# A change to a kernel

A Trainium2 kernel in Tile for eight cores. Each change is traced through the code before it is run; then its result is given, and at the end why.

## The inputs

From the reference program:

~~~python
kernel_name = 'mk_decoder_preln_d1_seqx_r4_251c52'
~~~

The reference program's inputs, by name, type and shape, before any split over the cores:

~~~text
x: bfloat16 [4, 1024, 256]
ctx_1024: bfloat16 [4, 77, 256]
L0_attn_qkv_w: bfloat16 [768, 256]
L0_attn_qkv_b: bfloat16 [768]
L0_attn_proj_w: bfloat16 [256, 256]
L0_attn_proj_b: bfloat16 [256]
L0_xattn_Wk: bfloat16 [256, 256]
L0_xattn_Wv: bfloat16 [256, 256]
L0_xattn_bv: bfloat16 [256]
L0_xattn_Wq: bfloat16 [256, 256]
L0_xattn_bq: bfloat16 [256]
L0_xattn_Wo: bfloat16 [256, 256]
L0_xattn_bo: bfloat16 [256]
L0_ffn_norm_weight: bfloat16 [256]
L0_ffn_router_w: bfloat16 [8, 256]
L0_ffn_router_b: bfloat16 [8]
L0_ffn_fc1_w: bfloat16 [8, 1024, 256]
L0_ffn_fc1_b: bfloat16 [8, 1024]
L0_ffn_fc2_w: bfloat16 [8, 256, 1024]
L0_ffn_fc2_b: bfloat16 [8, 256]
~~~

## The kernel

This version passes the check below. Parts that the changes do not touch are left out, as marked.

~~~python
import numpy as np
import ml_dtypes
import concourse.bass as bass
import concourse.tile as tile
from contextlib import ExitStack
from concourse import mybir
F32 = mybir.dt.float32
BF = mybir.dt.bfloat16
FH = mybir.dt.float16
AF = mybir.ActivationFunctionType
OP = mybir.AluOpType
AX = mybir.AxisListType
# ... lines 13 to 20 stand in the diff
    return {
        "x": (b, None, None),
        "ctx_1024": (b, None, None),
# ... lines 24 to 26 left out
def _tables():
    inv = (1.0 / np.float32(10000.0) ** (np.arange(0, 16, 2, dtype=np.float32) / np.float32(16))).astype(np.float32)
    fr = np.arange(1024).astype(np.float32)[:, None] * inv[None, :]
    emb = np.concatenate([fr, fr], -1)
    sgn = np.where(np.arange(16) % 2 == 0, -1.0, 1.0).astype(np.float32)
    cos = np.cos(emb)
# ... lines 33 to 37 left out
    for half in range(2):
        a, b = half * 512 + own, (1 - half) * 512 + oth
        res.append(np.concatenate([np.tile(m[i].T, (8, 1)) for i in (a, b) for m in (cos, sin)], 1))
    return np.ascontiguousarray(np.stack(res).astype(np.float16))
def _u16(a, dt):
    return np.ascontiguousarray(np.asarray(a).astype(dt)).view(np.uint16)
def kernel(tc: tile.TileContext, ins: dict, outs: list) -> None:
# ... lines 45 to 48 left out
    with ExitStack() as es:
        cpool = es.enter_context(tc.sbuf_pool(name="consts", bufs=1))
        wpool = es.enter_context(tc.sbuf_pool(name="work", bufs=2))
        epool = es.enter_context(tc.sbuf_pool(name="exps", bufs=3))
        ps1 = es.enter_context(ExitStack())
        pp = ps1.enter_context(tc.psum_pool(name="ps", bufs=2))
        pq = ps1.enter_context(tc.psum_pool(name="pq", bufs=1))
        nc.scalar.preload_act_table_set("natural_log_exp_and_others")
        def bank3(name, shape, dt):
            return pp.tile(shape, dt, name=name, tag="S")
        def bank1(name, shape, dt, tag):
            return pq.tile(shape, dt, name=name, tag=tag)
        idx = np.arange(128)
        perm = np.zeros((128, 128))
        perm[idx ^ 1, idx] = 1.0
        me = ((idx // 16) % 2 == 0).astype(np.float32)[:, None]
        ce = np.concatenate([_u16(np.eye(128), bf), _u16(perm, bf), _u16(np.eye(128), np.float16),
# ... lines 66 to 83 stand in the diff
        pid = nc.sync.partition_id()
        half = pid % 2
# ... lines 86 to 88 left out
        xo = x_d[0, bass.ds(half * 512, 512), :].rearrange("(a S t) d -> S a (t d)", a=16, S=8)
        nc.sync.dma_start(out=x_sb[:, 0:4, :].rearrange("p t d -> p (t d)"), in_=xo)
        wq_sb = cpool.tile([128, 6, 256], BF, name="wq_sb", tag="tH")
        nc.sync.dma_start(out=wq_sb[:], in_=ins["L0_attn_qkv_w"][:, :].rearrange("(i p) d -> p i d", p=128))
        tab = cpool.tile([128, 4, 512], FH, name="tab")
# ... lines 94 to 100 left out
        I_bf, P_bf, I_h = cet[:, 0:128], cet[:, 128:256], cet[:, 256:384].bitcast(FH)
# ... lines 102 to 105 left out
        for hh in range(2):
            nc.sync.dma_start(out=vrow[2 * hh:2 * hh + 2, :, 0:16],
                              in_=qb[512 + 128 * hh:640 + 128 * hh].rearrange("(j q d) -> q j d", j=4, q=2))
        wp_sb = cpool.tile([128, 2, 256], BF, name="wp_sb")
        nc.sync.dma_start(out=wp_sb[:], in_=ins["L0_attn_proj_w"][:, :].rearrange("(i p) d -> p i d", p=128))
        pb_b = cpool.tile([128, 256], BF, name="pb_b")
        nc.sync.dma_start(out=pb_b[:], in_=ins["L0_attn_proj_b"][:].unsqueeze(0).to_broadcast([128, 256]))
        w1_sb = cpool.tile([128, 8, 256], BF, name="w1_sb", tag="tC")
        nc.sync.dma_start(out=w1_sb[:], in_=ins["L0_ffn_fc1_w"][0, :, :].rearrange("(i p) d -> p i d", p=128))
        w2_sb = cpool.tile([128, 2, 1024], BF, name="w2_sb", tag="tD")
        nc.sync.dma_start(out=w2_sb[:], in_=ins["L0_ffn_fc2_w"][0, :, :].rearrange("(i p) d -> p i d", p=128))
        clt = cpool.tile([128, NCL], BF, name="clt")
        nc.sync.dma_start(out=clt[:], in_=cl_d[:, :])
        o = 0
# ... lines 120 to 130 stand in the diff
        for n in ("Wk", "Wv", "Wq", "Wo"):
            xw[n] = cpool.tile([128, 2, 257], BF, name="x" + n)
            nc.sync.dma_start(out=xw[n][:, :, 0:256], in_=ins["L0_xattn_" + n][:, :].rearrange("(i p) d -> p i d", p=128))
        xrow = cpool.tile([2, 2, 128], BF, name="xrow")
        nc.sync.dma_start(out=xrow[0:1], in_=ins["L0_xattn_bq"][:].unsqueeze(0).rearrange("a (i p) -> a i p", p=128))
        nc.sync.dma_start(out=xrow[1:2], in_=ins["L0_xattn_bv"][:].unsqueeze(0).rearrange("a (i p) -> a i p", p=128))
        bo_row = cpool.tile([1, 256], BF, name="bo_row")
        nc.sync.dma_start(out=bo_row[:], in_=ins["L0_xattn_bo"][:].unsqueeze(0))
        nw_row = cpool.tile([2, 128], BF, name="nw_row")
# ... lines 140 to 145 stand in the diff
        nc.sync.dma_start(out=b1_sb[:], in_=ins["L0_ffn_fc1_b"][:, :].rearrange("e (f p) -> (e f) p", p=128))
        b2_sb = cpool.tile([8, 256], BF, name="b2_sb")
        nc.sync.dma_start(out=b2_sb[:], in_=ins["L0_ffn_fc2_b"][:, :])
# ... lines 149 to 165 left out
        order.enter_context(tc.manual_schedule(engines={mybir.EngineType.PE}))
# ... lines 167 to 182 left out
        for dh in range(2):
# ... lines 184 to 205 left out
        def ln_stats(src, dst):
            st = wpool.tile([128, 6], F32, name="bnst")
            nc.vector.bn_stats(out=st[:], in_=src)
            nc.vector.bn_aggr(out=dst, in_=st[:])
# ... lines 210 to 219 left out
        def ln1_t(hb):
            if hb == 0:
                pt = bank3("pxt", [128, 2, 512], FH)
            else:
                pt = bank1("pxt1", [128, 2, 512], FH, "O")
# ... lines 225 to 232 left out
        def rope_a(which, hh, ti, tag="M"):
# ... lines 234 to 238 left out
            t1 = wpool.tile([128, 512], FH, name="t1")
            nc.vector.scalar_tensor_tensor(out=t1[:], in0=a[:], scalar=bcol[:, bi:bi + 1], in1=tab[:, 2 * ti, :], op0=OP.add, op1=OP.mult)
            rst[which, hh, ti] = t1
        def rope_b(which, hh, ti, early=False, tag="M"):
            col, bi = (0, hh) if which == "q" else (256, 2 + hh)
            c0 = col + 128 * hh
            t1 = rst[which, hh, ti]
            r = bank1("pr2", [128, 512], F32, tag)
            for dh in range(2):
                nc.tensor.matmul(r[:], lhsT=WR[:, dh, c0:c0 + 128], rhs=xT[ti][:, dh, :], start=(dh == 0), stop=(dh == 1))
            t2 = wpool.tile([128, 512], FH, name="t2")
            if early:
                rb = wpool.tile([128, 512], FH, name="rb")
                nc.scalar.activation(rb[:], r[:], AF.Identity, bias=bcol[:, 4 + bi:5 + bi])
                nc.vector.tensor_tensor(out=t2[:], in0=rb[:], in1=tab[:, 2 * ti + 1, :], op=OP.mult)
            else:
                nc.vector.scalar_tensor_tensor(out=t2[:], in0=r[:], scalar=bcol[:, 4 + bi:5 + bi], in1=tab[:, 2 * ti + 1, :], op0=OP.add, op1=OP.mult)
            if which == "q":
# ... lines 257 to 267 stand in the diff
            pv = bank1("pv", [128, 2, 256], F32, tag)
            for k in range(2):
                kt = kt2 * 2 + k
                for dh in range(2):
                    nc.tensor.matmul(pv[:, k, :], lhsT=xT[kt // 4][:, dh, (kt % 4) * 128:(kt % 4 + 1) * 128], rhs=WT[:, dh, 512:768],
                                     start=(dh == 0), stop=(dh == 1))
            dst, src = vaug[:, kt2 * 2:kt2 * 2 + 2, :, 0:16], pv[:].rearrange("p k (h d) -> p k h d", d=16)
            if eng is nc.scalar:
                nc.scalar.copy(dst, src)
            else:
                nc.vector.tensor_copy(dst, src)
# ... lines 279 to 285 left out
        AT = [[cpool.tile([128, 256], BF, name=f"AT{qc}{qd}") for qd in range(4)] for qc in range(2)]
# ... lines 287 to 299 left out
        def emit_pv(g, e):
            done = []
            for k in range(2):
                for u, (qc, hh, par, kp, j) in enumerate(groups[g]):
                    kt = 2 * kp + k
                    qd = 2 * hh + par
# ... lines 306 to 310 left out
                    if kt == 7 and j == 3:
                        done.append((qc, qd))
            for qc, qd in done:
                finish_quad(qc, qd)
        def finish_quad(qc, qd):
            ot = wpool.tile([128, 8, 32], F32, name="ot")
            nc.vector.transpose(ot[:].rearrange("p a b -> p (a b)"), ohalf[0][:, qd % 2, :])
            rr = rall[qc][:, qd, :]
            nc.vector.reciprocal(rr, ot[:, :, 16])
            an = anorm[qd % 2]
            nc.vector.tensor_tensor(out=an[:, :, 0:16], in0=ot[:, :, 0:16], in1=rr.unsqueeze(2).to_broadcast([128, 8, 16]), op=OP.mult)
# ... lines 322 to 328 stand in the diff
                for qd in range(4):
                    hh, par = qd // 2, qd % 2
                    src = wp_sb[:, f, 128 * hh:128 * hh + 128].rearrange("p (j q d) -> p j q d", q=2, d=16)[:, :, par, :]
                    nc.gpsimd.tensor_copy(wpad[:, f, qd, :, 0:16], src)
        def side_wp1(f):
            p = bank1("pwp", [128, 4, 128], BF, "M")
            for qd in range(4):
                nc.tensor.transpose(p[:, qd, :], wpad[:, f, qd, :, :].rearrange("p a b -> p (a b)"), I_bf)
            nc.vector.tensor_copy(WPT[:, :, f * 128:(f + 1) * 128], p[:])
        xst = {}
        def side_x012():
# ... lines 340 to 348 left out
            ctxT = cpool.tile([128, 2, 77], BF, name="ctxT")
            nc.vector.tensor_copy(ctxT[:], p[:, 8:164].rearrange("p (a b) -> p a b", a=2)[:, :, 0:77])
# ... lines 351 to 354 left out
            xst["cols"], xst["ctxT"], xst["woT"] = cols, ctxT, woT
            xst["B"] = cpool.tile([128, 2, 257], FH, name="Bm")
            xst["CT"] = cpool.tile([128, 2, 256], FH, name="CT")
        def side_x3(m):
# ... lines 359 to 365 stand in the diff
            for m in range(2):
# ... lines 367 to 378 stand in the diff
        def side_x5():
            p = bank1("px5", [128, 2, 256], F32, "M")
            for m in range(2):
                for e in range(2):
                    nc.tensor.matmul(p[:, m, :], lhsT=xw["Wv"][:, e, m * 128:(m + 1) * 128], rhs=xst["woT"][:, e, :], start=(e == 0), stop=(e == 1))
            nc.vector.tensor_copy(xst["CT"][:], p[:])
        def side_x7():
            p = bank1("px7", [77, 256], F32, "M")
            for k in range(2):
                nc.tensor.matmul(p[:], lhsT=xst["ctxT"][:, k, :], rhs=xst["CT"][:, k, :], start=(k == 0), stop=False)
            nc.tensor.matmul(p[:], lhsT=ONE_h[0:1, 0:77], rhs=xst["brow"][:], start=False, stop=True)
# ... lines 390 to 394 left out
        def side_w1(q4):
            p = bank1("pw1", [128, 4, 128], BF, "M")
            dh, fq = q4 // 2, q4 % 2
# ... lines 398 to 400 left out
        def side_w2(q4):
            p = bank1("pw2", [128, 2, 256], BF, "M")
            for k in range(2):
                f = q4 * 2 + k
                for h in range(2):
                    nc.tensor.transpose(p[:, k, h * 128:(h + 1) * 128], w2_sb[:, h, f * 128:(f + 1) * 128], I_bf)
            nc.vector.tensor_copy(mine2[:, q4 * 2:q4 * 2 + 2, :], p[:])
        def exchange(dst, src, **pat):
            with tc.collective(replica_groups=GROUPS, shared_outs=[dst], sems=1) as cc:
                (recv,) = cc.sems
                inc = cc.remote_dma_broadcast_einops(dst, src, remote_sem=recv, **pat)
                cc.wait_inc(recv, inc, acquire=[dst])
# ... lines 413 to 426 stand in the diff
            p = bank1("pvb", [128, 4], BF, "M")
            nc.tensor.transpose(p[:], vrow[:].rearrange("p a b -> p (a b)"), I_bf[0:4, 0:4])
            vcol = cpool.tile([128, 4], BF, name="vcol")
            nc.vector.tensor_copy(vcol[:], p[:])
            xst["vcol"] = vcol
        def side_vb1():
            p = bank1("pvb2", [128, 256], F32, "M")
            for qd in range(4):
                nc.tensor.matmul(p[:], lhsT=xst["vcol"][:, qd:qd + 1].to_broadcast([128, 128]), rhs=WPT[:, qd, :], start=(qd == 0), stop=(qd == 3))
            pbe = cpool.tile([128, 256], F32, name="pbe")
# ... lines 437 to 490 stand in the diff
        def t_et(qc):
            pe = bank1("pet", [77, 256], FH, "M")
            for k in range(2):
                nc.tensor.transpose(pe[:, k * 128:(k + 1) * 128], st["es", qc][:, k, :], I_h)
            esT = cpool.tile([77, 256], FH, name=f"esT{qc}")
# ... lines 496 to 537 stand in the diff
            ex = cpool.tile([128, 2, 8], F32, name=f"ex{qc}")
            nc.scalar.activation(ex[:], lg[:], AF.Exp)
# ... lines 540 to 555 stand in the diff
            0: [lambda: proj_v(2, nc.vector)], 1: [lambda: proj_v(3, nc.vector)], 2: [side_wt1],
            3: [lambda: rope_a("q", 1, 0)], 4: [lambda: rope_b("q", 1, 0), side_wp0],
            5: [lambda: rope_a("k", 1, 0)], 6: [lambda: rope_b("k", 1, 0)],
            7: [lambda: rope_a("k", 1, 1)], 8: [lambda: rope_b("k", 1, 1)],
            9: [lambda: side_w1(0)], 10: [lambda: side_w1(1)], 11: [lambda: side_w1(2)], 12: [lambda: side_w1(3), ex1],
# ... lines 561 to 569 stand in the diff
        proj_v(0, nc.scalar, "M")
        ln1_t(1)
        proj_v(1, nc.scalar, "M")
        rope_a("k", 0, 1, "M")
        rope_b("k", 0, 1, True, "O")
        for g in range(len(groups)):
            n = len(groups[g])
            e = epool.tile([128, 3, 2, 256], BF, name="e")
            nc.scalar.activation(e[:, 0:n, :, :], stiles[g][:, 0:n, :, :], AF.Exp, bias=-SHIFT, scale=0.25)
# ... lines 579 to 583 left out
                emit_pv(g, e)
            for f in side.pop(g, []):
# ... lines 586 to 637 stand in the diff
            for k in range(t):
                nc.tensor.matmul(ppos[:, t, :], lhsT=ONE_bf, rhs=M[:, k, :], start=False, stop=(k == t - 1))
        pos1 = cpool.tile([128, 4, 8], F32, name="pos1")
        nc.vector.scalar_tensor_tensor(out=pos1[:], in0=ppos[:], scalar=1.0, in1=M[:], op0=OP.add, op1=OP.mult)
        sel = cpool.tile([128, 4, 8, CAP], FH, name="sel", tag="tI")
        selw = cpool.tile([128, 4, 8, CAP], FH, name="selw", tag="tH")
# ... lines 644 to 652 stand in the diff
        nc.vector.tensor_reduce(out=gs[:], in_=gm[:], axis=AX.X, op=OP.add)
        nc.vector.tensor_scalar(out=gs[:], in0=gs[:], scalar1=1e-9, scalar2=None, op0=OP.max)
# ... lines 655 to 672 stand in the diff
        wgtT = cpool.tile([8, 4, 128], BF, name="wgtT")
        nc.vector.tensor_copy(wgtT[:], pwt[:])
        Y = cpool.tile([CAP, 8, 256], FH, name="Y", tag="tA")
        accs = [None, None]
        def ffn_h(e):
            ph = ph_pool.tile([128, 2, 512], F32, name="ph")
# ... lines 679 to 685 stand in the diff
            H = wpool.tile([128, 8, CAP], BF, name="H")
            nc.scalar.activation(H[:], hb[:], AF.Gelu)
            return H
        def ffn_y(e, H):
# ... lines 690 to 703 stand in the diff
                accs[1] = pm("acc1", [128, 2, 256], F32, "C")
                for a in accs:
                    nc.tensor.matmul(a[:].rearrange("p a b -> p (a b)"), lhsT=ONE_bf[0:1, :], rhs=zrow[:], start=True, stop=False)
                for t in range(4):
                    nc.tensor.matmul(accs[t // 2][:, t % 2, :], lhsT=wgtT[:, t, :], rhs=b2_sb[:], start=False, stop=False)
            for t in range(4):
                nc.tensor.matmul(accs[t // 2][:, t % 2, :], lhsT=selT[:, t, e, :], rhs=Y[:, e, :], start=False, stop=(e == 7 and t % 2 == 1))
# ... lines 711 to 718 stand in the diff
                if e >= 2:
                    combine(e - 2)
# ... lines 721 to 723 left out
        combine(7)
        fin = cpool.tile([128, 4, 256], BF, name="fin", tag="tC")
# ... lines 726 to 732 stand in the diff
                cc.wait_inc(cc.sems[t], inc, acquire=[allf[t][:]])
        for t in range(4):
            nc.sync.dma_start(out=ov[:, :, t, :], in_=allf[t][:])
~~~

## The check

Each version is built for the chip and then run in the instruction-level simulator with its race detector on. The run must end, and the outputs must be finite and agree with the reference within bounds. A version can fail by a data race, a semaphore race, a deadlock, NaN or inf, wrong values, a read of memory that it has not written, or a refusal by the build. The simulator fills memory that was never written with NaN and refuses most reads of bytes that still belong to an earlier tile. Tile gives a tile its slot at its first write; tiles of one tag take their slots in the order in which the code first writes them, while other ready work may be reordered; a deadlock over slots is found when the kernel is built.

## Change 1, to the kernel above

~~~diff
--- before.py
+++ after.py
@@ -13,8 +13,9 @@
 GROUPS = [list(range(8))]
 CAP = 96
 SHIFT = 64.0
-NIT = 6
-LSPAN = 32.0
+NIT = 5
+T1 = [-32.0, -24.0, -16.0, -12.0, -9.0, -7.0, -6.0, -5.0, -4.25, -3.5, -3.0, -2.5, -2.0, -1.5, -1.0, -0.5]
+XW = 272
 def input_shard_spec():
     b = ("core_a", "core_b")
     e = ("core_a", "core_b", "hbm")
@@ -66,18 +67,21 @@
                              _u16(me, np.float32), _u16(1 - me, np.float32)], 1)
         NCE = ce.shape[1]
         ce_d = nc.inline_tensor(ce.view(bf), name="const_early")
-        steps = [LSPAN * 16.0 ** -(k + 1) for k in range(NIT)]
-        offs = np.stack([(idx // 8) * st for st in steps], 1)
-        ck = np.zeros((128, NIT))
-        for k in range(NIT - 1):
-            ck[:, k] = -steps[k] + offs[:, k + 1]
-        thr0 = -LSPAN + offs[:, 0:1]
-        strow = np.concatenate([np.full((128, 16), st) for st in steps], 1)
+        t1 = np.array(T1)
+        wid = np.append(t1[1:], 0.0) - t1
+        thr0 = t1[idx // 8][:, None]
+        d_lo = np.append(0.0, t1[1:] - t1[:-1])
+        d_w = np.append(0.0, wid[1:] - wid[:-1])
+        offs = np.stack([(idx // 8) * 16.0 ** -k for k in range(1, NIT)], 1)
+        ck = np.stack([-16.0 ** -k + (offs[:, k] if k < NIT - 1 else 0.0 * idx) for k in range(1, NIT)], 1)
+        strow = np.concatenate([np.tile(np.concatenate([d_lo, d_w])[None, :], (128, 1))] +
+                               [np.full((128, 16), 16.0 ** -k) for k in range(1, NIT)], 1)
+        mth = (idx[:, None] // 8 == np.arange(16)[None, :]).astype(np.float32)
         cl = np.concatenate([
             _u16(np.ones((128, 128)), bf), _u16(idx[:, None] < idx[None, :], bf), _u16(np.ones((128, 128)), np.float16),
             _u16(np.tile(np.arange(1, CAP + 1)[None, :], (128, 1)), np.float16),
-            _u16(idx[:, None] // 8 == np.arange(16)[None, :], np.float16),
-            _u16(thr0, np.float32), _u16(ck, np.float32), _u16(strow, np.float32), _u16(np.eye(128), np.float32)], 1)
+            _u16(mth, np.float16), _u16(-0.5 * mth, np.float16),
+            _u16(thr0, np.float32), _u16(offs[:, 0:1], np.float32), _u16(ck, np.float32), _u16(strow, np.float32), _u16(np.eye(128), np.float32)], 1)
         NCL = cl.shape[1]
         cl_d = nc.inline_tensor(cl.view(bf), name="const_late")
         tab_d = nc.inline_tensor(_tables(), name="rope_tab")
@@ -120,11 +124,11 @@
         ONE_bf, U_bf, ONE_h = clt[:, 0:128], clt[:, 128:256], clt[:, 256:384].bitcast(FH)
         IOTA = clt[:, 384:384 + CAP].bitcast(FH)
         o = 384 + CAP
-        MTH = clt[:, o:o + 16].bitcast(FH)
-        clf = clt[:, o + 16:].bitcast(F32)
-        THR0, CK = clf[:, 0:1], clf[:, 1:1 + NIT]
-        STROW = clf[:, 1 + NIT:1 + NIT + 16 * NIT]
-        I_f = clf[:, 1 + 17 * NIT:1 + 17 * NIT + 128]
+        MTH, MTHN = clt[:, o:o + 16].bitcast(FH), clt[:, o + 16:o + 32].bitcast(FH)
+        clf = clt[:, o + 32:].bitcast(F32)
+        THR0, OFF1, CK = clf[:, 0:1], clf[:, 1:2], clf[:, 2:1 + NIT]
+        STROW = clf[:, 1 + NIT:1 + NIT + 16 * (NIT + 1)]
+        I_f = clf[:, 1 + NIT + 16 * (NIT + 1):1 + NIT + 16 * (NIT + 1) + 128]
         ctx_sb = cpool.tile([77, 256], BF, name="ctx_sb")
         nc.sync.dma_start(out=ctx_sb[:], in_=ins["ctx_1024"][0, :, :])
         xw = {}
@@ -140,6 +144,8 @@
         nc.sync.dma_start(out=nw_row[:], in_=ins["L0_ffn_norm_weight"][:].rearrange("(i p) -> i p", p=128))
         rw_sb = cpool.tile([8, 256], BF, name="rw_sb")
         nc.sync.dma_start(out=rw_sb[:], in_=ins["L0_ffn_router_w"][:, :])
+        nw8 = cpool.tile([8, 256], BF, name="nw8")
+        nc.sync.dma_start(out=nw8[:], in_=ins["L0_ffn_norm_weight"][:].unsqueeze(0).to_broadcast([8, 256]))
         rb_b = cpool.tile([128, 8], BF, name="rb_b")
         nc.sync.dma_start(out=rb_b[:], in_=ins["L0_ffn_router_b"][:].unsqueeze(0).to_broadcast([128, 8]))
         b1_sb = cpool.tile([64, 128], BF, name="b1_sb")
@@ -257,11 +263,11 @@
                 qr = wpool.tile([128, 512], FH, name="qr")
                 nc.vector.tensor_tensor(out=qr[:], in0=t1[:], in1=t2[:], op=OP.add)
                 for par in range(2):
-                    q = cpool.tile([128, 512], FH, name=f"q{hh}{par}")
+                    q = cpool.tile([128, 512], FH, name=f"q{hh}{par}", tag=f"tQ{hh}{par}")
                     (nc.vector if par == 0 else nc.gpsimd).tensor_scalar(out=q[:], in0=qr[:], scalar1=(ME if par == 0 else MO), scalar2=None, op0=OP.mult)
                     Qm[(hh, par)] = q
             else:
-                k = cpool.tile([128, 512], FH, name=f"k{hh}{ti}")
+                k = cpool.tile([128, 512], FH, name=f"k{hh}{ti}", tag=f"tK{hh}{ti}")
                 nc.vector.tensor_tensor(out=k[:], in0=t1[:], in1=t2[:], op=OP.add)
                 KT[(hh, ti)] = k
         def proj_v(kt2, eng, tag="M"):
@@ -322,7 +328,7 @@
             nc.vector.transpose(AT[qc][qd][:], an[:].rearrange("p a b -> p (a b)"))
         WPT = cpool.tile([128, 4, 256], BF, name="WPT")
         G = cpool.tile([128, 2, 77], FH, name="G")
-        Grow = cpool.tile([1, 77], FH, name="Grow")
+        Growb = cpool.tile([128, 77], F32, name="Growb")
         VO = cpool.tile([77, 256], FH, name="VO")
         def side_wp0():
             for f in range(2):
@@ -359,7 +365,11 @@
             p = bank1("px3", [128, 257], F32, "M")
             for e in range(2):
                 nc.tensor.matmul(p[:], lhsT=xw["Wk"][:, e, m * 128:(m + 1) * 128], rhs=xw["Wq"][:, e, :], start=(e == 0), stop=(e == 1))
-            nc.vector.tensor_copy(xst["B"][:, m, :], p[:])
+            bm = cpool.tile([128, 1], F32, name=f"bm{m}")
+            nc.vector.tensor_reduce(out=bm[:], in_=p[:, 0:256], axis=AX.X, op=OP.add)
+            nc.vector.tensor_scalar(out=bm[:], in0=bm[:], scalar1=1.0 / 256.0, scalar2=None, op0=OP.mult)
+            nc.vector.tensor_scalar(out=xst["B"][:, m, 0:256], in0=p[:, 0:256], scalar1=bm[:], scalar2=None, op0=OP.subtract)
+            nc.vector.tensor_copy(xst["B"][:, m, 256:257], p[:, 256:257])
         def side_x4():
             B, ctxT = xst["B"], xst["ctxT"]
             p = bank1("px4", [128, 512], F32, "M")
@@ -367,12 +377,12 @@
                 for k in range(2):
                     nc.tensor.matmul(p[:, m * 77:m * 77 + 77], lhsT=B[:, k, m * 128:(m + 1) * 128], rhs=ctxT[:, k, :], start=(k == 0), stop=(k == 1))
             for k in range(2):
-                nc.tensor.matmul(p[0:1, 154:231], lhsT=B[:, k, 256:257], rhs=ctxT[:, k, :], start=(k == 0), stop=(k == 1))
+                nc.tensor.matmul(p[:, 154:231], lhsT=B[:, k, 256:257].to_broadcast([128, 128]), rhs=ctxT[:, k, :], start=(k == 0), stop=(k == 1))
             for e in range(2):
                 nc.tensor.matmul(p[0:1, 256:512], lhsT=xst["cols"][:, 2 * e + 1:2 * e + 2], rhs=xst["woT"][:, e, :], start=(e == 0), stop=False)
             nc.tensor.matmul(p[0:1, 256:512], lhsT=ONE_bf[0:1, 0:1], rhs=bo_row[:], start=False, stop=True)
             nc.vector.tensor_copy(G[:], p[:, 0:154].rearrange("p (a b) -> p a b", a=2))
-            nc.vector.tensor_copy(Grow[:], p[0:1, 154:231])
+            nc.vector.tensor_copy(Growb[:], p[:, 154:231])
             brow = cpool.tile([1, 256], FH, name="brow")
             nc.vector.tensor_copy(brow[:], p[0:1, 256:512])
             xst["brow"] = brow
@@ -413,14 +423,24 @@
         nwc = cpool.tile([128, 2], F32, name="nwc")
         rwT = cpool.tile([128, 2, 8], FH, name="rwT")
         b1T = cpool.tile([128, 64], F32, name="b1T")
+        def side_cols0():
+            rw32 = cpool.tile([8, 256], F32, name="rw32")
+            rwm = cpool.tile([8, 1], F32, name="rwm")
+            nc.vector.tensor_tensor(out=rw32[:], in0=rw_sb[:], in1=nw8[:], op=OP.mult)
+            nc.vector.tensor_reduce(out=rwm[:], in_=rw32[:], axis=AX.X, op=OP.add)
+            nc.vector.tensor_scalar(out=rwm[:], in0=rwm[:], scalar1=1.0 / 256.0, scalar2=None, op0=OP.mult)
+            rwc = cpool.tile([8, 256], FH, name="rwc")
+            nc.vector.tensor_scalar(out=rwc[:], in0=rw32[:], scalar1=rwm[:], scalar2=None, op0=OP.subtract)
+            xst["rwc"] = rwc
         def side_cols():
             p = bank1("pc", [128, 96], BF, "M")
+            pf = p[:].bitcast(FH)
             nc.tensor.transpose(p[:, 0:2], nw_row[:], I_bf[0:2, 0:2])
             for i in range(2):
-                nc.tensor.transpose(p[:, 8 + 8 * i:16 + 8 * i], rw_sb[:, i * 128:(i + 1) * 128], I_bf[0:8, 0:8])
+                nc.tensor.transpose(pf[:, 8 + 8 * i:16 + 8 * i], xst["rwc"][:, i * 128:(i + 1) * 128], I_h[0:8, 0:8])
             nc.tensor.transpose(p[:, 32:96], b1_sb[:], I_bf[0:64, 0:64])
             nc.vector.tensor_copy(nwc[:], p[:, 0:2])
-            nc.vector.tensor_copy(rwT[:], p[:, 8:24].rearrange("p (a b) -> p a b", b=8))
+            nc.vector.tensor_copy(rwT[:], pf[:, 8:24].rearrange("p (a b) -> p a b", b=8))
             nc.vector.tensor_copy(b1T[:], p[:, 32:96])
         xb = cpool.tile([128, 4, 256], F32, name="xb", tag="tI")
         def side_vb0():
@@ -437,54 +457,62 @@
             nc.vector.tensor_tensor(out=pbe[:], in0=p[:], in1=pb_b[:], op=OP.add)
             for i in range(4):
                 nc.gpsimd.tensor_tensor(out=xb[:, i, :], in0=x_sb[:, i, :], in1=pbe[:], op=OP.add)
-        x2r = [cpool.tile([128, 2, 256], F32, name=f"x2r{qc}", tag=f"tC{qc}") for qc in range(2)]
+        x2r = [cpool.tile([128, 2, XW], F32, name=f"x2r{qc}") for qc in range(2)]
         xh3 = [cpool.tile([128, 2, 256], FH, name=f"xh3{qc}") for qc in range(2)]
-        lp = [cpool.tile([128, 2, 8], F32, name=f"lp{qc}") for qc in range(2)]
         vals = cpool.tile([128, 2, 256], F32, name="vals", tag="tB1")
         st = {}
-        def tail_tags(qc):
-            return ("M", "M") if qc == 0 else ("M", "O")
-        def t_proj(qc, k):
+        def t_tiles(qc):
+            st["x1", qc] = cpool.tile([128, 2, 256], F32, name=f"x1{qc}", tag=("tC", "tD")[qc])
+            st["x1h", qc] = cpool.tile([128, 2, 256], FH, name=f"x1h{qc}", tag=f"u{qc}")
+            st["mv2", qc] = cpool.tile([128, 2, 2], F32, name=f"mv2{qc}")
+        def t_pmm(qc, k, p):
+            for qd in range(4):
+                nc.tensor.matmul(p, lhsT=AT[qc][qd][:, k * 128:(k + 1) * 128], rhs=WPT[:, qd, :], start=(qd == 0), stop=(qd == 3))
+        def t_x1h(qc, k, p):
+            nc.vector.tensor_tensor(out=st["x1h", qc][:, k, :], in0=p, in1=xb[:, 2 * qc + k, :], op=OP.add)
+        def t_x1(qc, k, p):
+            x1 = st["x1", qc]
+            nc.vector.tensor_tensor(out=x1[:, k, :], in0=p, in1=xb[:, 2 * qc + k, :], op=OP.add)
+            ln_stats(x1[:, k, :], st["mv2", qc][:, k, :])
+        def t_proj0(k):
             if k == 0:
-                st["x1", qc] = cpool.tile([128, 2, 256], F32, name=f"x1{qc}", tag=("tC", "tD")[qc])
-                st["mv2", qc] = cpool.tile([128, 2, 2], F32, name=f"mv2{qc}")
-            x1, mv2 = st["x1", qc], st["mv2", qc]
-            p = bank1("pproj", [128, 256], F32, tail_tags(qc)[k])
-            for qd in range(4):
-                nc.tensor.matmul(p[:], lhsT=AT[qc][qd][:, k * 128:(k + 1) * 128], rhs=WPT[:, qd, :], start=(qd == 0), stop=(qd == 3))
-            nc.vector.tensor_tensor(out=x1[:, k, :], in0=p[:], in1=xb[:, 2 * qc + k, :], op=OP.add)
-            ln_stats(x1[:, k, :], mv2[:, k, :])
+                t_tiles(0)
+            p = bank1("pproj", [128, 256], F32, "M")
+            t_pmm(0, k, p[:])
+            t_x1h(0, k, p[:])
+            t_x1(0, k, p[:])
         def t_ln2(qc):
             rs2 = cpool.tile([128, 2], F32, name=f"rs2{qc}")
             nc.scalar.activation(rs2[:], st["mv2", qc][:, :, 1], AF.Ln, bias=EPS1)
             nc.scalar.activation(rs2[:], rs2[:], AF.Exp, scale=-0.5)
             st["rs2", qc] = rs2
         def t_xt2(qc):
-            xh2 = cpool.tile([128, 2, 256], FH, name=f"xh2{qc}", tag=f"u{qc}")
             xT2 = cpool.tile([128, 2, 256], FH, name=f"xT2{qc}", tag=f"v{qc}")
             pt = bank1("pxt2", [128, 2, 256], FH, "M")
-            mv2, rs2 = st["mv2", qc], st["rs2", qc]
-            for k in range(2):
-                nc.vector.tensor_scalar(out=xh2[:, k, :], in0=st["x1", qc][:, k, :], scalar1=mv2[:, k, 0:1], scalar2=rs2[:, k:k + 1],
-                                        op0=OP.subtract, op1=OP.mult)
+            for k in range(2):
                 for dh in range(2):
-                    nc.tensor.transpose(pt[:, dh, k * 128:(k + 1) * 128], xh2[:, k, dh * 128:(dh + 1) * 128], I_h)
-            nc.vector.tensor_copy(xT2[:], pt[:])
+                    nc.tensor.transpose(pt[:, dh, k * 128:(k + 1) * 128], st["x1h", qc][:, k, dh * 128:(dh + 1) * 128], I_h)
+            if qc == 0:
+                nc.vector.tensor_copy(xT2[:], pt[:])
+            else:
+                nc.scalar.copy(xT2[:], pt[:])
             st["xT2", qc] = xT2
         def t_sc(qc):
-            ps = bank1("psx", [128, 2, 128], F32, tail_tags(qc)[1])
+            ps = bank1("psx", [128, 2, 128], F32, "M" if qc == 0 else "O")
             xT2 = st["xT2", qc]
             for k in range(2):
                 for dh in range(2):
-                    nc.tensor.matmul(ps[:, k, 0:77], lhsT=xT2[:, dh, k * 128:(k + 1) * 128], rhs=G[:, dh, :], start=(dh == 0), stop=False)
-                nc.tensor.matmul(ps[:, k, 0:77], lhsT=ONE_h[0:1, :], rhs=Grow[:], start=False, stop=True)
+                    nc.tensor.matmul(ps[:, k, 0:77], lhsT=xT2[:, dh, k * 128:(k + 1) * 128], rhs=G[:, dh, :], start=(dh == 0), stop=(dh == 1))
+            sb = cpool.tile([128, 2, 77], F32, name=f"sb{qc}")
+            for k in range(2):
+                nc.vector.scalar_tensor_tensor(out=sb[:, k, :], in0=ps[:, k, 0:77], scalar=st["rs2", qc][:, k:k + 1], in1=Growb[:], op0=OP.mult, op1=OP.add)
             mx = cpool.tile([128, 2], F32, name=f"mx{qc}")
-            nc.vector.tensor_reduce(out=mx[:], in_=ps[:, :, 0:77], axis=AX.X, op=OP.max)
+            nc.vector.tensor_reduce(out=mx[:], in_=sb[:], axis=AX.X, op=OP.max)
             nc.vector.tensor_scalar(out=mx[:], in0=mx[:], scalar1=-1.0 / 16.0, scalar2=None, op0=OP.mult)
             es_t = cpool.tile([128, 2, 77], FH, name=f"es{qc}")
             ssum = cpool.tile([128, 2], F32, name=f"ssum{qc}")
             for k in range(2):
-                nc.scalar.activation(es_t[:, k, :], ps[:, k, 0:77], AF.Exp, bias=mx[:, k:k + 1], scale=1.0 / 16.0, accum_out=ssum[:, k:k + 1])
+                nc.scalar.activation(es_t[:, k, :], sb[:, k, :], AF.Exp, bias=mx[:, k:k + 1], scale=1.0 / 16.0, accum_out=ssum[:, k:k + 1])
             rsum = cpool.tile([128, 2], F32, name=f"rsum{qc}")
             nc.vector.reciprocal(rsum[:], ssum[:])
             st["es", qc], st["rsum", qc] = es_t, rsum
@@ -496,42 +524,47 @@
             nc.vector.tensor_copy(esT[:], pe[:])
             st["esT", qc] = esT
         def t_x2(qc):
-            x2 = cpool.tile([128, 2, 256], F32, name=f"x2{qc}", tag=("tA", "tB0")[qc])
-            p = bank1("px8", [128, 2, 256], F32, tail_tags(qc)[1])
+            x2 = cpool.tile([128, 2, XW], F32, name=f"x2{qc}", tag=("tA", "tA1")[qc])
+            x2h = cpool.tile([128, 2, 256], FH, name=f"x2h{qc}", tag=f"u{qc}")
+            p = bank1("px8", [128, 2, 256], F32, "M" if qc == 0 else "O")
             for k in range(2):
                 nc.tensor.matmul(p[:, k, :], lhsT=st["esT", qc][:, k * 128:(k + 1) * 128], rhs=VO[:], start=True, stop=True)
-            for k in range(2):
-                nc.vector.scalar_tensor_tensor(out=x2[:, k, :], in0=p[:, k, :], scalar=st["rsum", qc][:, k:k + 1],
-                                               in1=st["x1", qc][:, k, :], op0=OP.mult, op1=OP.add)
-            exchange(x2r[qc][:], x2[:], rearrange="R (S a) t d -> S (R a) t d")
+            for dst in (x2h, x2):
+                for k in range(2):
+                    nc.vector.scalar_tensor_tensor(out=dst[:, k, 0:256], in0=p[:, k, :], scalar=st["rsum", qc][:, k:k + 1],
+                                                   in1=st["x1", qc][:, k, :], op0=OP.mult, op1=OP.add)
+            st["x2", qc], st["x2h", qc] = x2, x2h
         def t_ln3(qc):
+            x2 = st["x2", qc]
             mv3 = cpool.tile([128, 2, 2], F32, name=f"mv3{qc}")
             rs3 = cpool.tile([128, 2], F32, name=f"rs3{qc}")
             for k in range(2):
-                ln_stats(x2r[qc][:, k, :], mv3[:, k, :])
+                ln_stats(x2[:, k, 0:256], mv3[:, k, :])
             nc.scalar.activation(rs3[:], mv3[:, :, 1], AF.Ln, bias=EPS2, scale=1.0 + 1e-5)
             nc.scalar.activation(rs3[:], rs3[:], AF.Exp, scale=-0.5)
-            st["mv3", qc], st["rs3", qc] = mv3, rs3
+            nc.gpsimd.tensor_copy(x2[:, :, 264:265], mv3[:, :, 0:1])
+            nc.gpsimd.tensor_copy(x2[:, :, 265:266], rs3[:].unsqueeze(2))
+            st["rs3", qc] = rs3
         def t_xt3(qc):
-            mv3, rs3 = st["mv3", qc], st["rs3", qc]
             pt = bank1("pxt3", [128, 2, 256], FH, "M")
             for k in range(2):
-                nc.vector.tensor_scalar(out=xh3[qc][:, k, :], in0=x2r[qc][:, k, :], scalar1=mv3[:, k, 0:1], scalar2=rs3[:, k:k + 1],
-                                        op0=OP.subtract, op1=OP.mult)
                 for dh in range(2):
-                    nc.tensor.transpose(pt[:, dh, k * 128:(k + 1) * 128], xh3[qc][:, k, dh * 128:(dh + 1) * 128], I_h)
-            xT3 = cpool.tile([128, 2, 256], FH, name=f"xT3{qc}", tag=f"u{qc}")
-            for dh in range(2):
-                nc.vector.tensor_scalar(out=xT3[:, dh, :], in0=pt[:, dh, :], scalar1=nwc[:, dh:dh + 1], scalar2=None, op0=OP.mult)
+                    nc.tensor.transpose(pt[:, dh, k * 128:(k + 1) * 128], st["x2h", qc][:, k, dh * 128:(dh + 1) * 128], I_h)
+            xT3 = cpool.tile([128, 2, 256], FH, name=f"xT3{qc}", tag=f"v{qc}")
+            if qc == 0:
+                nc.vector.tensor_copy(xT3[:], pt[:])
+            else:
+                nc.scalar.copy(xT3[:], pt[:])
             st["xT3", qc] = xT3
         def t_lg(qc):
             xT3 = st["xT3", qc]
-            pl = bank1("pl", [128, 2, 8], F32, tail_tags(qc)[1])
+            pl = bank1("pl", [128, 2, 8], F32, "M" if qc == 0 else "O")
             for k in range(2):
                 for dh in range(2):
                     nc.tensor.matmul(pl[:, k, :], lhsT=xT3[:, dh, k * 128:(k + 1) * 128], rhs=rwT[:, dh, :], start=(dh == 0), stop=(dh == 1))
             lg = cpool.tile([128, 2, 8], F32, name=f"lg{qc}")
-            nc.vector.tensor_tensor(out=lg[:], in0=pl[:], in1=rb_b[:].unsqueeze(1).to_broadcast([128, 2, 8]), op=OP.add)
+            for k in range(2):
+                nc.vector.scalar_tensor_tensor(out=lg[:, k, :], in0=pl[:, k, :], scalar=st["rs3", qc][:, k:k + 1], in1=rb_b[:], op0=OP.mult, op1=OP.add)
             lm = cpool.tile([128, 2], F32, name=f"lm{qc}")
             nc.vector.tensor_reduce(out=lm[:], in_=lg[:], axis=AX.X, op=OP.max)
             nc.vector.tensor_tensor(out=lg[:], in0=lg[:], in1=lm[:].unsqueeze(2).to_broadcast([128, 2, 8]), op=OP.subtract)
@@ -540,16 +573,25 @@
             ls = cpool.tile([128, 2], F32, name=f"ls{qc}")
             nc.vector.tensor_reduce(out=ls[:], in_=ex[:], axis=AX.X, op=OP.add)
             nc.scalar.activation(ls[:], ls[:], AF.Ln)
-            nc.vector.tensor_tensor(out=lp[qc][:], in0=lg[:], in1=ls[:].unsqueeze(2).to_broadcast([128, 2, 8]), op=OP.subtract)
+            lrep = cpool.tile([128, 2, 16, 8], F32, name=f"lrep{qc}", tag=("lrep", "tK00")[qc])
+            nc.vector.tensor_tensor(out=lrep[:], in0=lg[:].unsqueeze(2).to_broadcast([128, 2, 16, 8]),
+                                    in1=ls[:].unsqueeze(2).unsqueeze(3).to_broadcast([128, 2, 16, 8]), op=OP.subtract)
+            st["lrep", qc] = lrep
         def t_send(qc):
-            lrep = cpool.tile([128, 2, 16, 8], F32, name=f"lrep{qc}", tag=f"v{qc}")
-            nc.vector.tensor_copy(lrep[:], lp[qc][:].unsqueeze(2).to_broadcast([128, 2, 16, 8]))
+            lrep = st["lrep", qc]
             p = bank1("plr", [128, 2, 128], F32, "M")
             for k in range(2):
                 nc.tensor.transpose(p[:, k, :], lrep[:, k, :, :].rearrange("p a b -> p (a b)"), I_f)
-            lt = cpool.tile([128, 256], F32, name=f"lt{qc}")
+            lt = cpool.tile([128, 256], F32, name=f"lt{qc}", tag=("lt", "tK01")[qc])
             nc.vector.tensor_copy(lt[:], p[:].rearrange("p a b -> p (a b)"))
             exchange(vals[:, qc, :], lt[:], rearrange="R (g S) c -> S (g R) c")
+            nc.gpsimd.tensor_copy(st["x2", qc][:, :, 256:264], lrep[:, :, 0, :])
+            exchange(x2r[qc][:], st["x2", qc][:], rearrange="R (S a) t d -> S (R a) t d")
+        def t_norm(qc):
+            for k in range(2):
+                (nc.vector if qc == 0 else nc.gpsimd).tensor_scalar(
+                    out=xh3[qc][:, k, :], in0=x2r[qc][:, k, 0:256], scalar1=x2r[qc][:, k, 264:265], scalar2=x2r[qc][:, k, 265:266],
+                    op0=OP.subtract, op1=OP.mult)
         ex1 = lambda: exchange(w1all[:], mine1[:].rearrange("p a b -> p (a b)"), repeat="R p f -> S p R f")
         ex2 = lambda: exchange(w2all[:], mine2[:].rearrange("p a b -> p (a b)"), repeat="R p f -> S p R f")
         side = {
@@ -561,9 +603,9 @@
             13: [lambda: side_w2(0)], 14: [lambda: side_w2(1)], 15: [lambda: side_w2(2)], 16: [lambda: side_w2(3), ex2],
             17: [lambda: side_wp1(0), side_vb0], 18: [lambda: side_wp1(1)], 19: [side_vb1], 20: [side_x012],
             21: [lambda: side_x3(0)], 22: [lambda: side_x3(1)],
-            23: [lambda: t_proj(0, 0)], 24: [lambda: t_proj(0, 1)], 25: [side_x4, lambda: t_ln2(0)], 26: [side_x5], 27: [side_x7],
-            28: [lambda: t_xt2(0)], 29: [side_cols], 30: [lambda: t_sc(0)], 33: [lambda: t_et(0)], 35: [lambda: t_x2(0)],
-            37: [lambda: t_ln3(0)], 38: [lambda: t_xt3(0)], 40: [lambda: t_lg(0)], 42: [lambda: t_send(0)],
+            23: [lambda: t_proj0(0), side_cols0], 24: [lambda: t_proj0(1)], 25: [side_x4, lambda: t_ln2(0)], 26: [side_x5], 27: [side_x7],
+            28: [lambda: t_xt2(0)], 29: [side_cols], 30: [lambda: t_sc(0)], 33: [lambda: t_et(0)], 34: [lambda: t_x2(0)],
+            35: [lambda: t_ln3(0)], 36: [lambda: t_xt3(0)], 37: [lambda: t_lg(0)], 41: [lambda: t_send(0)],
         }
         emit_s(0)
         emit_s(1)
@@ -586,52 +628,83 @@
                 f()
         assert not side
         order.close()
-        t_proj(1, 0)
-        t_proj(1, 1)
-        for f in (t_ln2, t_xt2, t_sc, t_et, t_x2, t_ln3, t_xt3, t_lg, t_send):
+        pj = bank3("pproj1", [128, 2, 512], F32)
+        t_tiles(1)
+        for k in range(2):
+            t_pmm(1, k, pj[:, k, 0:256])
+        for k in range(2):
+            t_x1h(1, k, pj[:, k, 0:256])
+        t_xt2(1)
+        for k in range(2):
+            t_x1(1, k, pj[:, k, 0:256])
+        for f in (t_ln2, t_sc, t_et, t_x2, t_xt3, t_ln3, t_lg, t_send):
             f(1)
+        t_norm(0)
         ps1.close()
         ps2 = es.enter_context(ExitStack())
         ph_pool = ps2.enter_context(tc.psum_pool(name="ph", bufs=2))
         pm_pool = ps2.enter_context(tc.psum_pool(name="pm", bufs=1))
         def pm(name, shape, dt, tag):
             return pm_pool.tile(shape, dt, name=name, tag=tag)
-        lo = cpool.tile([128, 1], F32, name="lo0")
-        nc.vector.memset(lo[:], -LSPAN)
+        def small(name):
+            return wpool.tile([128, 1], F32, name=name)
+        tall = cpool.tile([128, 8], F32, name="tall")
+        junk = cpool.tile([128, 256], BF, name="junk", tag="tK10")
+        junka = cpool.tile([128, 256], BF, name="junka", tag="tK11")
+        junk16 = cpool.tile([128, 16], BF, name="junk16")
+        wck = cpool.tile([128, NIT - 1], F32, name="wck")
+        tmine = cpool.tile([128, 1], F32, name="tmine")
+        counting = es.enter_context(ExitStack())
+        counting.enter_context(nc.allow_low_precision(reason="counts of at most 256 are exact in fp16"))
         thr = THR0
-        junk = cpool.tile([128, 512], BF, name="junk")
-        junk16 = cpool.tile([128, 16], BF, name="junk16")
         for k in range(NIT):
-            cnt = wpool.tile([128, 1], FH, name="cnt")
-            nc.vector.tensor_scalar(out=junk[:], in0=vals[:].rearrange("p a b -> p (a b)"), scalar1=thr, scalar2=None, op0=OP.is_ge, op1=OP.add, accum_out=cnt[:])
+            cnt = wpool.tile([128, 2], FH, name="cnt")
+            nc.vector.tensor_scalar(out=junk[:], in0=vals[:, 0, :], scalar1=thr, scalar2=None, op0=OP.is_ge, op1=OP.add, accum_out=cnt[:, 0:1])
+            nc.scalar.activation(junka[:], vals[:, 1, :], AF.Sign, bias=thr, scale=-1.0, accum_out=cnt[:, 1:2])
             pc = pm("pcnt", [128, 16], F32, "A")
-            nc.tensor.matmul(pc[:], lhsT=cnt[:].to_broadcast([128, 128]), rhs=MTH, start=True, stop=True)
-            tmp = wpool.tile([128, 1], F32, name="tmp")
-            nc.vector.tensor_tensor(out=tmp[:], in0=lo[:], in1=CK[:, k:k + 1], op=OP.add)
-            lom = wpool.tile([128, 1], F32, name="lom")
-            nc.vector.tensor_scalar(out=lom[:], in0=lo[:], scalar1=-steps[k], scalar2=None, op0=OP.add)
-            nn = wpool.tile([128, 1], F32, name="nn")
-            nc.vector.scalar_tensor_tensor(out=junk16[:], in0=pc[:], scalar=511.5, in1=STROW[:, 16 * k:16 * k + 16],
-                                           op0=OP.is_ge, op1=OP.mult, accum_out=nn[:])
-            lo2 = wpool.tile([128, 1], F32, name="lo2")
-            if k < NIT - 1:
-                th2 = wpool.tile([128, 1], F32, name="th2")
-                nc.vector.tensor_tensor(out=th2[:], in0=nn[:], in1=tmp[:], op=OP.add)
-                thr = th2[:]
-            nc.vector.tensor_tensor(out=lo2[:], in0=nn[:], in1=lom[:], op=OP.add)
-            lo = lo2
-        tmine = cpool.tile([128, 1], F32, name="tmine")
-        nc.vector.tensor_copy(tmine[:], lo[:])
-        tall = cpool.tile([128, 8], F32, name="tall")
+            nc.tensor.matmul(pc[:], lhsT=cnt[:, 0:1].to_broadcast([128, 128]), rhs=MTH, start=True, stop=False)
+            nc.tensor.matmul(pc[:], lhsT=cnt[:, 1:2].to_broadcast([128, 128]), rhs=MTHN, start=False, stop=True)
+            lim = 511.5 - 8 * 128
+            if k == 0:
+                d, w = small("d"), cpool.tile([128, 1], F32, name="w")
+                lo = small("lo")
+                nc.vector.scalar_tensor_tensor(out=junk16[:], in0=pc[:], scalar=lim, in1=STROW[:, 16:32], op0=OP.is_ge, op1=OP.mult, accum_out=d[:])
+                nc.vector.tensor_scalar(out=w[:], in0=d[:], scalar1=float(T1[1] - T1[0]), scalar2=None, op0=OP.add)
+                d = small("d")
+                nc.vector.scalar_tensor_tensor(out=junk16[:], in0=pc[:], scalar=lim, in1=STROW[:, 0:16], op0=OP.is_ge, op1=OP.mult, accum_out=d[:])
+                nc.vector.tensor_scalar(out=lo[:], in0=d[:], scalar1=float(T1[0]), scalar2=None, op0=OP.add)
+                th = small("th")
+                nc.vector.scalar_tensor_tensor(out=th[:], in0=OFF1, scalar=w[:], in1=lo[:], op0=OP.mult, op1=OP.add)
+                nc.vector.tensor_scalar(out=wck[:], in0=CK, scalar1=w[:], scalar2=None, op0=OP.mult)
+                thr = th[:]
+            else:
+                d = small("d")
+                nc.vector.scalar_tensor_tensor(out=junk16[:], in0=pc[:], scalar=lim, in1=STROW[:, 16 + 16 * k:32 + 16 * k], op0=OP.is_ge, op1=OP.mult, accum_out=d[:])
+                if k < NIT - 1:
+                    tmp, lom = small("tmp"), small("lom")
+                    nc.vector.tensor_tensor(out=tmp[:], in0=lo[:], in1=wck[:, k - 1:k], op=OP.add)
+                    nc.vector.scalar_tensor_tensor(out=lom[:], in0=w[:], scalar=-16.0 ** -k, in1=lo[:], op0=OP.mult, op1=OP.add)
+                    th = small("th")
+                    nc.vector.scalar_tensor_tensor(out=th[:], in0=d[:], scalar=w[:], in1=tmp[:], op0=OP.mult, op1=OP.add)
+                    lo = small("lo")
+                    nc.vector.scalar_tensor_tensor(out=lo[:], in0=d[:], scalar=w[:], in1=lom[:], op0=OP.mult, op1=OP.add)
+                    thr = th[:]
+                else:
+                    tmp = small("tmp")
+                    nc.vector.tensor_tensor(out=tmp[:], in0=lo[:], in1=wck[:, k - 1:k], op=OP.add)
+                    nc.vector.scalar_tensor_tensor(out=tmine[:], in0=d[:], scalar=w[:], in1=tmp[:], op0=OP.mult, op1=OP.add)
+            if k == 1:
+                t_norm(1)
+        counting.close()
         exchange(tall[:], tmine[:], repeat="R p f -> S p (R f)")
         M = cpool.tile([128, 4, 8], BF, name="M")
         prob = cpool.tile([128, 4, 8], F32, name="prob")
         for qc in range(2):
-            nc.scalar.activation(prob[:, 2 * qc:2 * qc + 2, :], lp[qc][:], AF.Exp)
+            nc.scalar.activation(prob[:, 2 * qc:2 * qc + 2, :], x2r[qc][:, :, 256:264], AF.Exp)
         gdum = cpool.tile([128, 1], F32, name="gdum")
         nc.scalar.activation(gdum[:], prob[:, 3, 0:1], AF.Gelu)
         for qc in range(2):
-            nc.vector.tensor_tensor(out=M[:, 2 * qc:2 * qc + 2, :], in0=lp[qc][:], in1=tall[:].unsqueeze(1).to_broadcast([128, 2, 8]), op=OP.is_ge)
+            nc.vector.tensor_tensor(out=M[:, 2 * qc:2 * qc + 2, :], in0=x2r[qc][:, :, 256:264], in1=tall[:].unsqueeze(1).to_broadcast([128, 2, 8]), op=OP.is_ge)
         ppos = pm("ppos", [128, 4, 8], F32, "A")
         for t in range(4):
             nc.tensor.matmul(ppos[:, t, :], lhsT=U_bf, rhs=M[:, t, :], start=True, stop=(t == 0))
@@ -644,9 +717,11 @@
         selT = cpool.tile([CAP, 4, 8, 128], FH, name="selT", tag="tG")
         def one_hot(eng, t, e):
             eng.tensor_scalar(out=sel[:, t, e, :], in0=IOTA, scalar1=pos1[:, t, e:e + 1], scalar2=None, op0=OP.is_equal)
-        for t in range(4):
-            for e in range(4):
-                one_hot(nc.vector, t, e)
+        def sel_pair(q):
+            for t in range(4):
+                for e in (2 * q, 2 * q + 1):
+                    one_hot(nc.vector, t, e)
+        sel_pair(0)
         gm = cpool.tile([128, 4, 8], F32, name="gm")
         nc.gpsimd.tensor_tensor(out=gm[:], in0=prob[:], in1=M[:], op=OP.mult)
         gs = cpool.tile([128, 4], F32, name="gs")
@@ -655,18 +730,17 @@
         nc.vector.reciprocal(gs[:], gs[:])
         wgt = cpool.tile([128, 4, 8], F32, name="wgt")
         nc.vector.tensor_tensor(out=wgt[:], in0=gm[:], in1=gs[:].unsqueeze(2).to_broadcast([128, 4, 8]), op=OP.mult)
-        xeT = [cpool.tile([128, 2, 4 * CAP], FH, name=f"xeT{q}") for q in range(2)]
+        xeT = [cpool.tile([128, 2, 2 * CAP], FH, name=f"xeT{q}", tag=f"tQ{q // 2}{q % 2}") for q in range(4)]
         def gather(q):
+            pg = pm("pg", [128, 2, 256], F32, "E")
             for dh in range(2):
-                pg = pm("pg", [128, 4 * CAP], F32, "B" if dh == 0 else "C")
                 for t in range(4):
-                    nc.tensor.matmul(pg[:], lhsT=xh3[t // 2][:, t % 2, dh * 128:(dh + 1) * 128],
-                                     rhs=sel[:, t, 4 * q:4 * q + 4, :].rearrange("p a b -> p (a b)"), start=(t == 0), stop=(t == 3))
-                nc.scalar.activation(xeT[q][:, dh, :], pg[:], AF.Copy, scale=nwc[:, dh:dh + 1])
+                    nc.tensor.matmul(pg[:, dh, 0:2 * CAP], lhsT=xh3[t // 2][:, t % 2, dh * 128:(dh + 1) * 128],
+                                     rhs=sel[:, t, 2 * q:2 * q + 2, :].rearrange("p a b -> p (a b)"), start=(t == 0), stop=(t == 3))
+            for dh in range(2):
+                nc.scalar.activation(xeT[q][:, dh, :], pg[:, dh, 0:2 * CAP], AF.Copy, scale=nwc[:, dh:dh + 1])
         gather(0)
-        for t in range(4):
-            for e in range(4, 8):
-                one_hot(nc.gpsimd if e == 7 else nc.vector, t, e)
+        sel_pair(1)
         pwt = pm("pwt", [8, 4, 128], F32, "A")
         for t in range(4):
             nc.tensor.transpose(pwt[:, t, :], wgt[:, t, :], I_f)
@@ -679,7 +753,7 @@
             for f in range(8):
                 for dh in range(2):
                     nc.tensor.matmul(ph[:, f // 4, (f % 4) * CAP:(f % 4 + 1) * CAP], lhsT=w1all[:, e, dh * 1024 + f * 128:dh * 1024 + (f + 1) * 128],
-                                     rhs=xeT[e // 4][:, dh, (e % 4) * CAP:(e % 4 + 1) * CAP], start=(dh == 0), stop=(dh == 1))
+                                     rhs=xeT[e // 2][:, dh, (e % 2) * CAP:(e % 2 + 1) * CAP], start=(dh == 0), stop=(dh == 1))
             hb = wpool.tile([128, 8, CAP], BF, name="hb")
             nc.vector.tensor_tensor(out=hb[:].rearrange("p (a b) c -> p a b c", a=2), in0=ph[:, :, 0:4 * CAP].rearrange("p a (b c) -> p a b c", c=CAP),
                                     in1=b1T[:, e * 8:e * 8 + 8].rearrange("p (a b) -> p a b", a=2).unsqueeze(3).to_broadcast([128, 2, 4, CAP]), op=OP.add)
@@ -690,14 +764,14 @@
             py = pm("py", [CAP, 256], F32, "D")
             for f in range(8):
                 nc.tensor.matmul(py[:], lhsT=H[:, f, :], rhs=w2all[:, e, f * 256:(f + 1) * 256], start=(f == 0), stop=(f == 7))
-            nc.vector.tensor_copy(Y[:, e, :], py[:])
+            nc.scalar.copy(Y[:, e, :], py[:])
         def sel_t(e):
             for t in range(4):
                 nc.vector.tensor_scalar(out=selw[:, t, e, :], in0=IOTA, scalar1=pos1[:, t, e:e + 1], scalar2=wgt[:, t, e:e + 1], op0=OP.is_equal, op1=OP.mult)
             pst = pm("pst", [CAP, 4, 128], FH, "A")
             for t in range(4):
                 nc.tensor.transpose(pst[:, t, :], selw[:, t, e, :], I_h)
-            nc.vector.tensor_copy(selT[:, :, e, :], pst[:])
+            nc.scalar.copy(selT[:, :, e, :], pst[:])
         def combine(e):
             if e == 0:
                 accs[0] = pm("acc0", [128, 2, 256], F32, "B")
@@ -711,8 +785,10 @@
         prev = None
         for e in range(8):
             H = ffn_h(e)
-            if e == 0:
-                gather(1)
+            if e % 2 == 0 and e < 6:
+                gather(e // 2 + 1)
+                if e < 4:
+                    sel_pair(e // 2 + 2)
             sel_t(e)
             if prev is not None:
                 ffn_y(*prev)
@@ -726,7 +802,7 @@
         allf = [cpool.tile([128, 8, 256], BF, name=f"allf{t}", tag=("tI", "tH", "tE", "tF")[t]) for t in range(4)]
         ov = out.rearrange("b s d -> (b s) d").rearrange("(p S t) d -> p S t d", S=8, t=4)
         for t in range(4):
-            nc.vector.tensor_tensor(out=fin[:, t, :], in0=accs[t // 2][:, t % 2, :], in1=x2r[t // 2][:, t % 2, :], op=OP.add)
+            nc.vector.tensor_tensor(out=fin[:, t, :], in0=accs[t // 2][:, t % 2, :], in1=x2r[t // 2][:, t % 2, 0:256], op=OP.add)
         with tc.collective(replica_groups=GROUPS, shared_outs=[a[:] for a in allf], sems=4) as cc:
             for t in range(4):
                 inc = cc.remote_dma_broadcast_einops(allf[t][:], fin[:, t, :], remote_sem=cc.sems[t], repeat="R p f -> S p R f")
~~~

### Trace

1. Hunks in order:
 - Constants: NIT 5, T1 (16 thresholds), XW 272.
 - Const table: `mth`, `-0.5*mth`, thr0, OFF1, ck, strow.
 - Slices of `clt`: MTHN, OFF1, CK, STROW, I_f.
 - New `nw8` [8,256] and its DMA.
 - q/k tiles get tags tQ../tK...
 - Grow becomes `Growb` [128,77] F32.
 - side_x3 centres B; side_x4 broadcasts the bias row to 128 partitions.
 - side_cols0 makes centred `rwc`; side_cols transposes it in an FH view.
 - Tail: x2r width 272 and untagged, x1h on u{qc}, xT2 and xT3 on v{qc}, `sb`, x2h, lrep/lt on tK00/tK01 for qc=1, t_norm.
 - The side schedule moves.
 - The last tail uses `pproj1` on tag S.
 - Threshold search: vector plus scalar counts, `wck`, `tmine`.
 - prob and M read x2r columns 256:264.
 - sel_pair; xeT in four tiles on tQ..; `pg` moves from PSUM tags B/C to "E".
 - ffn_h index; scalar copies; gather inside the expert loop; fin reads 0:256.

2. Const layout. In 2-byte columns: 384 + 96 = 480, MTH 480:496, MTHN 496:512, floats from 512 (byte 1024, 4-byte aligned). Floats: thr0 at 0, OFF1 at 1, ck at 2:6 (NIT-1 = 4 columns), strow from 6 = 1+NIT, then I_f. strow holds 32 + 4·16 = 96 = 16·(NIT+1). Slices and table agree.

3. Search arithmetic. At k=0, if n thresholds pass, the sum of d_lo over n entries is t1[n-1]-t1[0], and `lo` adds T1[0]. The d_w sum gives wid[n-1]-wid[0], and 8.0 is added back. Round 1 threshold is lo + w·(idx//8)/16 through OFF1. For k=1, `tmp` = lo + w·(-1/16 + off/256) and `th` = d·w + tmp, the next grid. At k=4, STROW[:, 80:96] is the last block, CK column 3 is -16^-4, and `tmine` = lo + (n-1)·w·16^-4. It is consistent.

4. Does the Sign count match? Sign(thr - v) sums to 256 - 2·count per partition, so -0.5 times it is count - 128. Eight partitions give a shift of 8·128, matching `lim = 511.5 - 8 * 128`. A tie counts a half and is rare. Counts of at most 256 are exact in fp16, and `allow_low_precision` is entered before the loop.

5. Rotating work tiles: `lo` and `d` have two buffers. At k=0 the first `d` is read into `w` before the second `d` is written. At k=1 the new `lo` reads lom, d and w, not the old slot. `w` is in cpool. Nothing here waits on itself.

6. Centring. px3 row i, column j contracts Wk and Wq. The reduce runs over j, which is x1's feature, so G annihilates x1's mean. `rs2` multiplies in t_sc, and Growb is added unscaled. `rwc` does the same for the router with `rs3`, its norm weight folded in through `nw8`. Values agree with the old path.

7. PSUM operands: each new vector instruction in x3, t_x1h and t_lg has one PSUM tensor input; the others are SBUF. GpSimd ops (`tensor_copy` on x2, t_norm(1)) have SBUF operands only. These are legal.

8. Slots u/v: x1h is last read in t_xt2, before x2h's first write in t_x2. xT2 is last read in t_sc, before xT3. Tags tK00 and tK01 hold 1024 B; lrep is 2·16·8·4 = 1024 B and lt is 1024 B. xeT is 2·192·2 = 768 B in a 1024 B tQ slot. No cycle arises.

9. `pproj1` [128,2,512] F32 is two banks on tag S, whose tiles hold up to three. The two k groups sit in separate banks, so neither start flag clears the other's bits.

10. Is every byte of x2 written before the send? Writes are 0:256 (t_x2), 264 and 265 (t_ln3), 256:264 (t_send). `exchange(x2r[qc][:], st["x2", qc][:], ...)` reads all 272 columns. Columns 266:272 of both halves have no writer in any x2 function. For qc=0 the slot is tA. Whether an earlier tile held it stands in left-out lines, but the bytes are unwritten by x2 either way. Nothing reads x2r 266:272 afterwards. This is a read of unwritten bytes when the simulator reaches it.

11. PSUM totals after `ps1.close()`. The whole PSUM is 8 banks of 2 KiB per partition, as the Trainium skill's PSUM page states. `ph_pool` has bufs=2, and `ph = ph_pool.tile([128, 2, 512], F32, name="ph")` is 2·512·4 = 4096 B, two banks, so 4 banks. `pm_pool` has bufs=1, with one slot per tag, padded to a bank:
 - A: pcnt, ppos, pwt, pst.
 - B: `pm("acc0", ..., "B")`.
 - C: `pm("acc1", [128, 2, 256], F32, "C")`.
 - D: `pm("py", [CAP, 256], F32, "D")`.
 - E, new: `pm("pg", [128, 2, 256], F32, "E")`, 2048 B, one bank.
 That is 5 banks. 4 + 5 = 9 banks, or 18432 B against 16384 B.

12. Does anything shrink to make room? Before the change pg used "B"/"C", sharing with the accumulators, so A to D plus ph came to exactly 8. No hunk removes a tag or changes ph's shape or its bufs. acc0, acc1, py and pst keep B, C, D and A, and both pools are open together in `ps2` during the expert loop. Freeing ps1 is already assumed in the count of 8. The reason for E is visible: gathers 1 to 3 now run while accs are live (combine(0) opens at e=2). The ninth bank has nowhere to go.

13. Remaining places: sel_pair(2) at e=0 precedes gather(2) at e=2, and sel_pair(3) at e=2 precedes gather(3) at e=4. xeT index e//2 runs 0 to 3. ScalarE copies from PSUM to SBUF are legal.

14. Weighing. Two faults remain: the 9-bank PSUM demand, met at build on every schedule, and the unwritten pad of x2 in the exchange, met only in a run. The build comes first. The forecast is a refusal for lack of PSUM space; had it built, the pad read would be the next failure.

Verdict before the run: the build refuses it (chance of passing: 4 in 100).

### Result

The version was refused by the build.

~~~text
ValueError: Not enough space for pool "pm" with 10 kb per partition, max_allocated=0 in MemoryType.PSUM. There was 4 banks left
Pool allocated at kernel.py:738
~~~

## Trying a fix

Steps 11 and 12 found this fault: "pm" asks for 10 kb, its tags A to E, against the 4 banks that `ph` leaves. Tag "D" can serve `pg`, since each `py` is copied out before the next gather. Step 10's unwritten pad columns 266:272 also get a memset.

~~~diff
--- before.py
+++ after.py
@@ -587,4 +587,5 @@
             exchange(vals[:, qc, :], lt[:], rearrange="R (g S) c -> S (g R) c")
             nc.gpsimd.tensor_copy(st["x2", qc][:, :, 256:264], lrep[:, :, 0, :])
+            nc.gpsimd.memset(st["x2", qc][:, :, 266:272], 0.0)
             exchange(x2r[qc][:], st["x2", qc][:], rearrange="R (S a) t d -> S (R a) t d")
         def t_norm(qc):
@@ -733,5 +734,5 @@
         xeT = [cpool.tile([128, 2, 2 * CAP], FH, name=f"xeT{q}", tag=f"tQ{q // 2}{q % 2}") for q in range(4)]
         def gather(q):
-            pg = pm("pg", [128, 2, 256], F32, "E")
+            pg = pm("pg", [128, 2, 256], F32, "D")
             for dh in range(2):
                 for t in range(4):
~~~

The pool "pm" falls to four tags of one bank, so with the four banks of `ph` the total is exactly 8. `pg` and `py` alternate on "D" in code order, each needing only earlier work, so no cycle arises; "B" and "C" stay with the accumulators. The memset leaves no unwritten column in the sent x2. Risks are an SBUF total resting on left-out tiles and a hidden fault in the long search rewrite. A pass is likelier than not. Chance of passing: 77 in 100.

The patched version passed the check.

The run confirms that the pools now fit and that the whole version passes; it was not run on a chip. The move of `pg` to "D" cures the refusal. It gives up a bank of its own for `pg`, which now shares one slot with `py`. The two do not strictly alternate in code order, as the forecast had it: `gather(0)` and `gather(1)` both come before the first `py`. No cycle arises from this, since each tile on "D" is copied out by work that needs no later tile of the tag. Tag "A" is another place with room. No run tested the memset alone, so its need is not proven; a narrower `XW` would also leave no unwritten column.

## Why change 1 failed

The deciding rule is the capacity of 8 banks of 2 KiB per partition, from the Trainium skill's PSUM page; the message confirms it by the banks it counts as left. Each tag of a pool with `bufs=1` costs at least one whole bank, however small its tiles. Before the change `pg` shared the tags "B" and "C" with the accumulators, which kept the demand at exactly the capacity.

On a chip. The build refuses this version, so no program exists and nothing reaches a chip.

The trace in hindsight. Step 11 decided it, and its sum agrees with the message.

Step 12 has a false reason: "gathers 1 to 3 now run while accs are live". `gather(1)` is issued at e=0 and `gather(2)` at e=2 ahead of that trip's `combine(0)`, which opens the accumulators. Only `gather(3)`, at e=4, follows it. The bank sum does not depend on this.

Step 10's second fault was never run by itself: columns 266:272 of `x2` have no printed writer, yet the exchange reads all 272. The patched version fills them with a memset ahead of the exchange, so its pass does not show whether the check would have refused them.

Step 7's "has one PSUM tensor input" should read at most one: the scaling of `bm` in `side_x3` and the write of `lrep` in `t_lg` have none. The rule it checks still holds.

Step 9's "up to three" rests on left-out tile shapes.

To carry over. When a change gives a PSUM tile a new tag, add up tags × bufs × banks over all the PSUM pools open together and compare the sum with 8 banks. When a tile is widened and then sent whole, list a writer for each added column.
